# Moving one more attention step ahead of each expert pass (the BEFORE and BETWEEN schedule constants)

A Trainium2 kernel in raw Bass, reviewed for correctness before it was run.

## The reference

~~~python
import numpy as np
import jax
import jax.numpy as jnp
def _softmax(x, axis=-1):
    return jax.nn.softmax(x, axis=axis)
def _gelu(x):
    return jax.nn.gelu(x, approximate=True)
def _silu(x):
    return jax.nn.silu(x)
def _sigmoid(x):
    return jax.nn.sigmoid(x)
def _layernorm(x, axis=-1, eps=1e-05):
    m = jnp.mean(x, axis=axis, keepdims=True)
    v = jnp.var(x, axis=axis, keepdims=True)
    return (x - m) / jnp.sqrt(v + eps)
def _scatter_add(tgt, idx, src, axis=0):
    return tgt.at[idx].add(src)
def _segment_sum(src, seg, n):
    return jax.ops.segment_sum(src, seg, n)
kernel_name = 'mk_recurrent_d1_jaxref_r8_c5c083'
def setup_inputs(seed: int=0):
    np.random.seed(seed)
    _w = jnp.asarray
    def _L0_attn_setup():
        import jax, jax.numpy as jnp
        import numpy as np
        INV_SQRT2 = 0.7071067811865476
        def _haar_wavedec(x, level):
            details = []
            a = x
            for _ in range(level):
                e, o = (a[:, :, 0::2, :], a[:, :, 1::2, :])
                details.append((e - o) * INV_SQRT2)
                a = (e + o) * INV_SQRT2
            return [a] + details[::-1]
        def _haar_idwt_step(a, d):
            e = (a + d) * INV_SQRT2
            o = (a - d) * INV_SQRT2
            B, H, Lh, Dh = a.shape
            return jnp.stack([e, o], axis=3).reshape(B, H, 2 * Lh, Dh)
        key = jax.random.key(seed)
        ks = jax.random.split(key, 6)
        B, L, D, H, M = (8, 512, 128, 16, 3)
        Dh = D // H
        return {'query': jax.random.normal(ks[0], (B, L, D), jnp.float32), 'W_qkv': jax.random.normal(ks[1], (3 * D, D), jnp.float32) * 0.02, 'b_qkv': jnp.zeros((3 * D,), jnp.float32), 'W_out': jax.random.normal(ks[2], (D, D), jnp.float32) * 0.02, 'b_out': jnp.zeros((D,), jnp.float32), 'weight_q': jax.random.normal(ks[3], (H, M, Dh), jnp.float32), 'weight_v': jax.random.normal(ks[4], (H, M, Dh), jnp.float32)}
    _L0_attn_in = _L0_attn_setup()
    def _L0_ffn_setup():
        import jax, jax.numpy as jnp
        import numpy as np
        D = 128
        E = 8
        H = 256
        TOP_K = 2
        ALPHA = 0.5
        LN_EPS = 1e-05
        def _experts_all(x, W1, b1, W2, b2):
            h = jax.nn.relu(jnp.einsum('bld,edh->eblh', x, W1) + b1[:, None, None, :])
            return jnp.einsum('eblh,ehd->ebld', h, W2) + b2[:, None, None, :]
        def _selected_expert(x, expert_idx, W1, b1, W2, b2):
            oh = jax.nn.one_hot(expert_idx, E, dtype=x.dtype)
            return jnp.einsum('ebld,ble->bld', _experts_all(x, W1, b1, W2, b2), oh)
        def _layer_norm(x, gamma, beta):
            mu = jnp.mean(x, axis=-1, keepdims=True)
            var = jnp.mean(jnp.square(x - mu), axis=-1, keepdims=True)
            return (x - mu) * jax.lax.rsqrt(var + LN_EPS) * gamma + beta
        key = jax.random.key(seed)
        ks = jax.random.split(key, 8)
        x = jax.random.normal(ks[0], (2, 256, D), dtype=jnp.float32)
        gate_W = jax.random.normal(ks[1], (D, E), dtype=jnp.float32) * 0.02
        gate_b = jnp.zeros((E,), dtype=jnp.float32)
        W1 = jax.random.normal(ks[2], (E, D, H), dtype=jnp.float32) * 0.02
        b1 = jnp.zeros((E, H), dtype=jnp.float32)
        W2 = jax.random.normal(ks[3], (E, H, D), dtype=jnp.float32) * 0.02
        b2 = jnp.zeros((E, D), dtype=jnp.float32)
        ln_gamma = jnp.ones((D,), dtype=jnp.float32)
        ln_beta = jnp.zeros((D,), dtype=jnp.float32)
        return {'x': x, 'gate_W': gate_W, 'gate_b': gate_b, 'W1': W1, 'b1': b1, 'W2': W2, 'b2': b2, 'ln_gamma': ln_gamma, 'ln_beta': ln_beta}
    _L0_ffn_in = _L0_ffn_setup()
    _d = {'L0_attn_query': _L0_attn_in['query'], 'L0_attn_W_qkv': _L0_attn_in['W_qkv'], 'L0_attn_b_qkv': _L0_attn_in['b_qkv'], 'L0_attn_W_out': _L0_attn_in['W_out'], 'L0_attn_b_out': _L0_attn_in['b_out'], 'L0_attn_weight_q': _L0_attn_in['weight_q'], 'L0_attn_weight_v': _L0_attn_in['weight_v'], 'L0_ffn_gate_W': _L0_ffn_in['gate_W'], 'L0_ffn_gate_b': _L0_ffn_in['gate_b'], 'L0_ffn_W1': _L0_ffn_in['W1'], 'L0_ffn_b1': _L0_ffn_in['b1'], 'L0_ffn_W2': _L0_ffn_in['W2'], 'L0_ffn_b2': _L0_ffn_in['b2'], 'L0_ffn_ln_gamma': _L0_ffn_in['ln_gamma'], 'L0_ffn_ln_beta': _L0_ffn_in['ln_beta']}
    _x0 = _d['L0_attn_query']
    _d['L0_attn_query'] = jax.random.normal(jax.random.fold_in(jax.random.key(seed), 1), (16, 256, 128), dtype=_x0.dtype)
    del _x0
    return _d
def reference(L0_attn_query, L0_attn_W_qkv, L0_attn_b_qkv, L0_attn_W_out, L0_attn_b_out, L0_attn_weight_q, L0_attn_weight_v, L0_ffn_gate_W, L0_ffn_gate_b, L0_ffn_W1, L0_ffn_b1, L0_ffn_W2, L0_ffn_b2, L0_ffn_ln_gamma, L0_ffn_ln_beta):
    def _L0_attn_ref(query, W_qkv, b_qkv, W_out, b_out, weight_q, weight_v):
        import jax, jax.numpy as jnp
        import numpy as np
        INV_SQRT2 = 0.7071067811865476
        def _haar_wavedec(x, level):
            details = []
            a = x
            for _ in range(level):
                e, o = (a[:, :, 0::2, :], a[:, :, 1::2, :])
                details.append((e - o) * INV_SQRT2)
                a = (e + o) * INV_SQRT2
            return [a] + details[::-1]
        def _haar_idwt_step(a, d):
            e = (a + d) * INV_SQRT2
            o = (a - d) * INV_SQRT2
            B, H, Lh, Dh = a.shape
            return jnp.stack([e, o], axis=3).reshape(B, H, 2 * Lh, Dh)
        B, L, D = query.shape
        H, M, Dh = weight_q.shape
        qkv = query @ W_qkv.T + b_qkv
        q = qkv[..., :D].reshape(B, L, H, Dh).transpose(0, 2, 1, 3)
        v = qkv[..., 2 * D:].reshape(B, L, H, Dh).transpose(0, 2, 1, 3)
        cq = _haar_wavedec(q, M)
        cv = _haar_wavedec(v, M)
        prod = []
        for j in range(M):
            wq = weight_q[None, :, j, None, :]
            wv = weight_v[None, :, j, None, :]
            prod.append(cq[j] * wq * (cv[j] * wv))
        prod.append(cq[M] * cv[M])
        a = prod[0]
        for d in prod[1:]:
            a = _haar_idwt_step(a, d)
        out = a.transpose(0, 2, 1, 3).reshape(B, L, D)
        return out @ W_out.T + b_out
    def _L0_ffn_ref(x, gate_W, gate_b, W1, b1, W2, b2, ln_gamma, ln_beta):
        import jax, jax.numpy as jnp
        import numpy as np
        D = 128
        E = 8
        H = 256
        TOP_K = 2
        ALPHA = 0.5
        LN_EPS = 1e-05
        def _experts_all(x, W1, b1, W2, b2):
            h = jax.nn.relu(jnp.einsum('bld,edh->eblh', x, W1) + b1[:, None, None, :])
            return jnp.einsum('eblh,ehd->ebld', h, W2) + b2[:, None, None, :]
        def _selected_expert(x, expert_idx, W1, b1, W2, b2):
            oh = jax.nn.one_hot(expert_idx, E, dtype=x.dtype)
            return jnp.einsum('ebld,ble->bld', _experts_all(x, W1, b1, W2, b2), oh)
        def _layer_norm(x, gamma, beta):
            mu = jnp.mean(x, axis=-1, keepdims=True)
            var = jnp.mean(jnp.square(x - mu), axis=-1, keepdims=True)
            return (x - mu) * jax.lax.rsqrt(var + LN_EPS) * gamma + beta
        residual = x
        gate_logits = jnp.einsum('bld,de->ble', x, gate_W) + gate_b
        gate_weights = jax.nn.softmax(gate_logits, axis=-1)
        topk_vals, topk_idx = jax.lax.top_k(gate_weights, TOP_K)
        boost = jax.lax.stop_gradient(x)
        outs = []
        for i in range(TOP_K):
            eo = _selected_expert(boost, topk_idx[:, :, i], W1, b1, W2, b2)
            outs.append(eo)
            if i < TOP_K - 1:
                boost = boost + ALPHA * jax.lax.stop_gradient(eo)
        fused = sum((topk_vals[:, :, i:i + 1] * outs[i] for i in range(TOP_K)))
        return _layer_norm(residual + fused, ln_gamma, ln_beta)
    x = L0_attn_query
    xn = _layernorm(x, axis=-1)
    s = _L0_attn_ref(xn, L0_attn_W_qkv, L0_attn_b_qkv, L0_attn_W_out, L0_attn_b_out, L0_attn_weight_q, L0_attn_weight_v)
    g = _silu(_L0_ffn_ref(xn, L0_ffn_gate_W, L0_ffn_gate_b, L0_ffn_W1, L0_ffn_b1, L0_ffn_W2, L0_ffn_b2, L0_ffn_ln_gamma, L0_ffn_ln_beta))
    x = x + s * g
    return x
_drawn_inputs = setup_inputs
def setup_inputs(seed=0):
    import zlib
    import numpy as np
    out = dict(_drawn_inputs(seed))
    spreads = {'L0_attn_b_qkv': (0.0, 0.8),
     'L0_attn_b_out': (0.0, 0.1),
     'L0_ffn_gate_b': (0.0, 0.8),
     'L0_ffn_b1': (0.0, 0.8),
     'L0_ffn_b2': (0.0, 0.8),
     'L0_ffn_ln_gamma': (1.0, 0.6),
     'L0_ffn_ln_beta': (0.0, 0.8)}
    factors = {'L0_attn_W_qkv': 6.238,
     'L0_attn_W_out': 5.361,
     'L0_attn_weight_q': 7.125,
     'L0_attn_weight_v': 6.673,
     'L0_ffn_gate_W': 8.0,
     'L0_ffn_W1': 8.0,
     'L0_ffn_W2': 8.0}
    for name, (base, spread) in spreads.items():
        noise = np.random.default_rng([zlib.crc32(name.encode()), seed]).standard_normal(out[name].shape)
        drawn = base * np.exp(spread * noise) if base else spread * noise
        out[name] = jnp.asarray(drawn.astype(out[name].dtype))
    for name, factor in factors.items():
        out[name] = (out[name] * factor).astype(out[name].dtype)
    return out
~~~

## The kernel before

This version passed the check below.

Parts that the change does not touch are left out, as marked.

~~~python
from contextlib import ExitStack
import numpy as np
import concourse.bass as bass
from concourse import mybir
F32 = mybir.dt.float32
BF16 = mybir.dt.bfloat16
I32 = mybir.dt.int32
U32 = mybir.dt.uint32
ALU = mybir.AluOpType
ACT = mybir.ActivationFunctionType
AX_X = mybir.AxisListType.X
P = 128
E = 8
H = 256
TOKENS = 16 * 256
TILES = TOKENS // P
GT = 8
GROUPS = TILES // GT
ST = 4
STEPS = TILES // ST
K = 2
REG = TOKENS + P
ROWS = (E + 1) * REG
EXPERT_TILES = TILES - 1 + E
RING = 8
NORM_V = (5, 2, 2, 2)
BEFORE = 4
BETWEEN = 5
LN_GROUPS = ((0, 1), (1, GROUPS))
PAIR = 2
TABLE = 48
PADS = 12
W1_COLS = H + 2
ROW1 = P + 4
ROW2 = 2 * P + 2
NOWHERE = 1.0e6
EPS = 1e-5
C1 = 0.7071067811865476
def haar_matrix():
    c = np.float32(C1)
    m = np.zeros((P, P), np.float32)
    for k in range(P // 8):
        m[8 * k:8 * k + 8, k] = c * c * c
        m[8 * k:8 * k + 4, 16 + k] = c * c * c
        m[8 * k + 4:8 * k + 8, 16 + k] = -c * c * c
    for k in range(P // 4):
        m[4 * k:4 * k + 2, 32 + k] = c * c
        m[4 * k + 2:4 * k + 4, 32 + k] = -c * c
    for k in range(P // 2):
        m[2 * k, 64 + k] = c
        m[2 * k + 1, 64 + k] = -c
    return m
LEVELS = ((0, 16), (16, 32), (32, 64), (64, 128))
def consts():
    pad1 = np.zeros((P, ROW1), np.float32)
    pad1[:, P] = pad1[:, P + 3] = NOWHERE
    pad2 = np.zeros((P, ROW2), np.float32)
    pad2[:, 2 * P + 1] = NOWHERE
    p, t = np.arange(P), np.arange(TILES)
    line = np.concatenate([np.arange(E), np.tile(np.arange(E) * REG, K),
                           np.tril(np.ones((E, E))).ravel(), np.arange(EXPERT_TILES)]).astype(np.float32)
    square = {"identity": np.eye(P), "haar": haar_matrix(), "before": np.triu(np.ones((P, P)), 1),
              "tok": t[None, :] * P + p[:, None], "lines": np.tile(line, (P, 1))}
    return {"consts": np.concatenate([np.asarray(v, np.float32) for v in square.values()], axis=1),
            "haar_t": np.ascontiguousarray(haar_matrix().T), "pad1": pad1, "pad2": pad2}
def build(nc, io, out):
    ctx = ExitStack()
    with ctx:
        def sb(name, shape, dt=F32):
            return ctx.enter_context(nc.sbuf_tensor(name, shape, dt))
        def sem(name):
            return ctx.enter_context(nc.semaphore(name))
        rows1_dram = nc.dram_tensor("rows1", [ROWS, ROW1], F32).ap()
        rows2_dram = nc.dram_tensor("rows2", [ROWS, ROW2], F32).ap()
        z_dram = nc.dram_tensor("z_by_token", [TOKENS, P], F32).ap()
        b2_dram = nc.dram_tensor("b2_parts", [3, E, P], BF16).ap()
        wq, wv, wo = (sb(n, [P, P]) for n in ("wq", "wv", "wo"))
        vectors_bc = sb("vectors_bc", [P, 3 * P])
        bo_bc, gamma_bc, beta_bc = (vectors_bc[:, n * P:(n + 1) * P] for n in range(3))
        gw = sb("gw", [P, E])
        gb_bc = sb("gb_bc", [P, E])
        att_cols = sb("att_cols", [P, 8])
        att_scale = sb("att_scale", [P, 6])
        haar_t = sb("haar_t_sb", [P, P])
        before = sb("before_sb", [P, P], BF16)
        ones = sb("ones", [P, P], BF16)
        LINE = E + K * E + E * E + EXPERT_TILES
        consts_sb = sb("consts_sb", [P, 3 * P + TILES + LINE])
        ident, haar, before_f = (consts_sb[:, n * P:(n + 1) * P] for n in range(3))
        tok = consts_sb[:, 3 * P:3 * P + TILES]
        lines = consts_sb[:, 3 * P + TILES:]
        iota_e = lines[:, 0:E]
        region = lines[:, E:E + K * E]
        tril = lines[:, E + K * E:E + K * E + E * E]
        iota_t = lines[:, E + K * E + E * E:]
        pad1, pad2 = sb("pad1_sb", [P, ROW1]), sb("pad2_sb", [P, ROW2])
        eps_col = sb("eps_col", [P, 1])
        warm = sb("warm", [P, 1])
        w2 = sb("w2_sb", [P, E * 2 * P])
        w1_all = sb("w1_all", [P, E * W1_COLS])
        w1 = [sb(f"w1_{j}", [P, W1_COLS]) for j in range(2 * PAIR)]
        b2_row = sb("b2_row", [E, P])
        b2_rest = sb("b2_rest", [E, 2, P])
        b2_part = sb("b2_part", [E, 3, P], BF16)
        b2 = sb("b2_sb", [P, E * P], BF16)
        x = sb("x", [P, TILES * P])
        s = sb("s", [P, TILES * P])
        rows = [sb(f"rows_{b}", [P, GT, ROW1]) for b in range(GROUPS)]
        slot1 = [sb(f"slot1_{b}", [P, GT], I32) for b in range(GROUPS)]
        stats = sb("stats", [P, TILES, 6])
        moments = sb("moments", [P, TILES, 2])
        dev = sb("dev", [P, TILES])
        rstd = sb("rstd", [P, TILES])
        shift = sb("shift", [P, TILES])
        xt = [sb(f"xt_{u}", [P, ST * P]) for u in range(2)]
        hx = [sb(f"hx_{n}", [P, ST * P]) for n in range(STEPS)]
        logits = sb("logits", [P, GT, E])
        top = sb("top", [P, GT, 8])
        top_at = sb("top_at", [P, GT, 8], U32)
        onehot = sb("onehot", [P, GT, K, E], BF16)
        shifted = sb("shifted", [P, GT, E + 1])
        expd = sb("expd", [P, GT, E + 1])
        total = sb("total", [P, GT])
        places = sb("places", [P, GT, K * E])
        chosen = sb("chosen", [P, GT, K, E])
        slots = sb("slots", [P, GT, K])
        carry = sb("carry", [P, K * E])
        qw = [sb(f"qw_{b}", [P, ST * P]) for b in range(2)]
        prod = [sb(f"prod_{b}", [P, ST * P]) for b in range(2)]
        y_sb = [sb(f"y_sb_{b}", [P, ST * P]) for b in range(2)]
        counts = sb("counts", [1, K * E])
        counts_i = sb("counts_i", [1, K * E], I32)
        n_tiles = sb("n_tiles", [1, K * E])
        tri = sb("tri", [1, K, E, E])
        ends = sb("ends", [1, K, E])
        past = sb("past", [1, K, EXPERT_TILES, E])
        past_n = sb("past_n", [1, K, EXPERT_TILES, E])
        t_expert = sb("t_expert", [1, K, EXPERT_TILES])
        t_start = sb("t_start", [1, K, EXPERT_TILES])
        t_row = sb("t_row", [1, K, EXPERT_TILES])
        table_row = sb("table_row", [1, K * TABLE], I32)
        table_expert = sb("table_expert", [1, K * TABLE], I32)
        pad_at = sb("pad_at", [1, K * PADS], I32)
        row_in = [sb(f"row_in_{j}", [P, ROW2]) for j in range(RING)]
        row_out = [sb(f"row_out_{j}", [P, ROW2]) for j in range(RING)]
        place = [sb(f"place_{j}", [P, 1], I32) for j in range(RING)]
        et = [sb(f"et_{b}", [P, P]) for b in range(2)]
        hid = [sb(f"hid_{b}", [P, 2 * P]) for b in range(2)]
        res = [sb(f"res_{b}", [P, P]) for b in range(2)]
        cent = [sb(f"cent_{b}", [P, P]) for b in range(4)]
        st2 = [sb(f"st2_{b}", [P, 6]) for b in range(2)]
        mv2 = [sb(f"mv2_{b}", [P, 2]) for b in range(2)]
        std2 = [sb(f"std2_{b}", [P, 1]) for b in range(2)]
        rstd2 = [sb(f"rstd2_{b}", [P, 1]) for b in range(2)]
        z = sb("z", [P, TILES * P])
        bank = [ctx.enter_context(nc.psum_tensor(f"bank{i}", [P, 512], F32)) for i in range(8)]
        ps_x, ps_lg, ps_rk, ps_q, ps_v, ps_y, ps_s = bank[0:2], bank[2], bank[3], bank[4], bank[5], bank[6], bank[7]
        ps_t, ps_h, ps_o = bank[0:2], bank[2:4], bank[4:6]
        x_in = [sem(f"x_in_{g}") for g in range(GROUPS + 1)]
        const_in = sem("const_in")
        att_in = sem("att_in")
        late_in = sem("late_in")
        b_in = sem("b_in")
        zeroed = sem("zeroed")
        set_up = sem("set_up")
        b_parts = sem("b_parts")
        b_stored = sem("b_stored")
        b_loaded = sem("b_loaded")
        stats_done = sem("stats_done")
        moments_done = sem("moments_done")
        dev_done = sem("dev_done")
        rstd_done = sem("rstd_done")
        shift_done = sem("shift_done")
        xn_done = sem("xn_done")
        xn_act = sem("xn_act")
        gate_in = sem("gate_in")
        gate_bias_in = sem("gate_bias_in")
        xt_psum = sem("xt_psum")
        xt_sbuf = sem("xt_sbuf")
        logits_psum = sem("logits_psum")
        logits_sbuf = sem("logits_sbuf")
        top_done = sem("top_done")
        top_at_done = sem("top_at_done")
        onehot_done = sem("onehot_done")
        shifted_done = sem("shifted_done")
        exp_done = sem("exp_done")
        total_done = sem("total_done")
        weight1_done = sem("weight1_done")
        rank_psum = sem("rank_psum")
        places_done = sem("places_done")
        carry_done = sem("carry_done")
        chosen_done = sem("chosen_done")
        slots_done = sem("slots_done")
        meta_done = sem("meta_done")
        sent = [[sem(f"sent_{b}_{t}") for t in range(GT)] for b in range(GROUPS)]
        hx_psum = sem("hx_psum")
        hx_sbuf = sem("hx_sbuf")
        q_psum = sem("q_psum")
        v_psum = sem("v_psum")
        qw_done = sem("qw_done")
        prod_done = sem("prod_done")
        y_psum = sem("y_psum")
        y_sbuf = sem("y_sbuf")
        s_psum = sem("s_psum")
        s_sbuf = sem("s_sbuf")
        table_step = sem("table_step")
        table_done = sem("table_done")
        pads_known = sem("pads_known")
        pads1 = sem("pads1")
        pads2 = sem("pads2")
        class Pass:
            def __init__(self, k):
                self.k = k
                self.rows_in = [sem(f"p{k}_rows_in_{j}") for j in range(RING)]
                self.sent = [sem(f"p{k}_sent_{j}") for j in range(RING)]
                self.et_psum = sem(f"p{k}_et_psum")
                self.et_sbuf = sem(f"p{k}_et_sbuf")
                self.hid_psum = sem(f"p{k}_hid_psum")
                self.hid_sbuf = sem(f"p{k}_hid_sbuf")
                self.o_psum = sem(f"p{k}_o_psum")
                self.o_read = sem(f"p{k}_o_read")
                self.row_done = sem(f"p{k}_row_done")
                self.row_read = self.row_done if k == 0 else sem(f"p{k}_row_read")
                self.scattering = sem(f"p{k}_scattering")
                if k == 1:
                    self.stats = sem(f"p{k}_stats")
                    self.moments = sem(f"p{k}_moments")
                    self.std = sem(f"p{k}_std")
# ... lines 229 to 354 left out
        def _(pe):
# ... lines 356 to 448 left out
            pe.wait_ge(att_in, 16 * 6)
            for n in range(BEFORE):
                attention(n)
            pe.wait_ge(b_loaded, 16)
            pe.wait_ge(late_in, 16 * 5)
            pe.wait_ge(prod_done, BEFORE)
            pe.wait_ge(hx_sbuf, BEFORE + GROUPS)
            for ps in passes:
                def turn_rows(turn, j):
# ... lines 458 to 474 left out
                if ps.k == 1:
                    pe.wait_ge(passes[0].o_read, EXPERT_TILES)
                    for n in range(BEFORE, BETWEEN):
                        attention(n)
                    pe.wait_ge(prod_done, BETWEEN)
                    pe.wait_ge(hx_sbuf, min(BETWEEN + GROUPS, STEPS))
                pe.wait_ge(table_done, ps.k + 1)
                first = entries(pe, table_expert, ps.k, 0, 4)
# ... lines 483 to 502 left out
            pe.wait_ge(passes[1].o_read, EXPERT_TILES)
            for n in range(BETWEEN, STEPS + 1):
                attention(n)
        @block.scalar
        def _(act):
# ... lines 508 to 578 left out
            act.wait_ge(set_up, 4)
            for n in range(BEFORE):
                attention(n)
            act.wait_ge(late_in, 16 * 5)
            act.wait_ge(table_done, 1)
            for ps in passes:
# ... lines 585 to 602 left out
                if ps.k == 1:
                    for n in range(BEFORE, BETWEEN):
                        attention(n)
                    act.wait_ge(table_done, 2)
# ... lines 607 to 624 left out
                if ps.k == 1:
                    for t in range(EXPERT_TILES - 2, EXPERT_TILES):
                        deviation(t, t % RING)
            for n in range(BETWEEN, STEPS + 1):
                attention(n)
            act.activation(warm[:, :], eps_col[:, 0:1], ACT.Silu)
# ... lines 631 to 634 left out
        def _(dve):
# ... lines 636 to 800 left out
            tile_table(0)
            for n in range(2, BEFORE):
                attention(n)
            tile_table(1)
# ... lines 805 to 818 left out
            tiles(dve, RING, EXPERT_TILES, step1)
            for n in range(BEFORE, BETWEEN):
                attention(n)
            ps2 = passes[1]
# ... lines 823 to 868 left out
            for n in (t - 2, t - 1):
                invert(n, n % RING)
                finish(n, n % RING)
            for n in range(BETWEEN, STEPS + 1):
                attention(n)
            dve.wait_ge(s_sbuf, STEPS)
# ... lines 875 to 881 left out
def kernel(L0_attn_query, L0_attn_W_qkv, L0_attn_b_qkv, L0_attn_W_out, L0_attn_b_out, L0_attn_weight_q,
# ... lines 883 to 902 left out
    io = {n: nc.dram_tensor(f"in_{n}", v.shape, mybir.dt.from_np(v.dtype), kind="ExternalInput").ap()
          for n, v in arrays.items()}
    out = nc.dram_tensor("out", (16, 256, P), F32, kind="ExternalOutput").ap()
# ... lines 906 to 909 left out
~~~

## The change

The kernel interleaves eight pipelined attention steps with two passes over the routed expert tiles. The change raises `BEFORE` from 4 to 5 and `BETWEEN` from 5 to 6. Five attention steps then run before the first expert pass, one runs between the passes, and the rest run after the second. The aim is to give the engines more useful work while the routing tables, scatters and gathers of the expert path are in flight, without changing any arithmetic.

~~~diff
--- before.py
+++ after.py
@@ -23,10 +23,10 @@
 ROWS = (E + 1) * REG
 EXPERT_TILES = TILES - 1 + E
 RING = 8
 NORM_V = (5, 2, 2, 2)
-BEFORE = 4
-BETWEEN = 5
+BEFORE = 5
+BETWEEN = 6
 LN_GROUPS = ((0, 1), (1, GROUPS))
 PAIR = 2
 TABLE = 48
 PADS = 12
~~~

## The check

The check is the build for the chip, then a run in the instruction-level simulator with its race detector on. The run must end, and the outputs must be finite and agree with the reference within bounds. The ways it can end:

A. it passes
B. a data race: two accesses to the same memory (SBUF, PSUM or DRAM) that nothing orders, a PSUM bank conflict among them
C. a semaphore race: a wait that different increments can meet, or an increment or clear that is not ordered with a wait and can change what the wait sees
D. deadlock or hang: instructions wait on each other for ever, whether the build finds the cycle, the simulator stops, or the run times out
E. NaN or inf turns up in an output or on the way
F. wrong values: finite, but they differ from the reference by more than the check allows
G. a read of memory that was never written or still holds another tile's data, or an access out of bounds
H. the build refuses the kernel: no space, an operand or instruction that the hardware rules do not allow, or a check of the builder such as low-precision accumulation
I. the chip stops the program with an error

## The review, before the run

**Constants.** `TILES` = 4096/128 = 32, `GT` = 8 gives `GROUPS` = 4, and `ST` = 4 gives `STEPS` = 8. Only `BEFORE` (4 to 5) and `BETWEEN` (5 to 6) move, so every use of them needs checking.

**Loop coverage.** PE and ACT run `range(BEFORE)`, `range(BEFORE, BETWEEN)` and `range(BETWEEN, STEPS + 1)`, which become 0..4, 5 and 6..8. DVE shows `range(2, BEFORE)` between `tile_table(0)` and `tile_table(1)`, then the same two later ranges. Its first two steps must come earlier, in code not shown. Each engine still covers steps 0..8 once and in order. The split falls in the same place on all three, so the attention handshakes stay paired.

**Buffers of the attention steps.** `qw`, `prod` and `y_sb` are double-buffered and indexed by step. Their order inside `attention` does not depend on where the expert pass is inserted. `hx` has one buffer per step, so moving a step earlier reuses nothing there.

**PSUM handover.** The expert pass reuses banks 0 to 5: `ps_t, ps_h, ps_o = bank[0:2], bank[2:4], bank[4:6]`. These overlap `ps_x`, `ps_lg`, `ps_rk`, `ps_q` and `ps_v`. Before its first pass PE waits on `prod_done` and `hx_sbuf`, so that the attention readers have left the banks. `pe.wait_ge(prod_done, BEFORE)` now asks for 5. DVE runs `attention(4)` before pass 0, so that count is reachable. Before pass 1, `prod_done` must reach 6, and `attention(5)` supplies it.

**The doubtful wait.** `pe.wait_ge(hx_sbuf, BEFORE + GROUPS)` asked for 4 + 4 = 8 and now asks for 5 + 4 = 9.

- The threshold reads as one Haar product per group in the routing phase (4), plus one more per attention step.
- There are only `STEPS` = 8 Haar outputs: `hx = [sb(f"hx_{n}", ...) for n in range(STEPS)]`. Step n would produce `hx[n + 4]`, so n = 3 fills the last one, and `attention(4)` has nothing left to copy.
- The sibling wait before the second pass is written `min(BETWEEN + GROUPS, STEPS)`. At the old `BETWEEN` = 5 the unclamped sum was already 9, so the author had to clamp it to 8. The first wait has no clamp. It was right only because 4 + 4 does not exceed `STEPS`.

With `hx_sbuf` ending at 8, PE stops at this wait before its first expert transpose. No later code can add a ninth increment. PE's own remaining work lies behind the wait, and `hx` has no ninth buffer to fill.

ACT and DVE then enter pass 0 and wait for PE products such as `et_psum` and `hid_psum`, which never come. The scatters and the second pass wait behind them. The run cannot end.

**Other failures considered.** If the wait could pass, waiting for a larger count would only add ordering, so it opens no PSUM conflict. Moving `attention(4)` ahead of pass 0 keeps the engines' relative order, and no race is visible before the stall. SBUF and semaphore allocation do not depend on the two constants. Shapes, dtypes and numerics are untouched. `attention` bodies are not shown, so the single-increment-per-step reading of `hx_sbuf` rests on the two thresholds and the buffer count, which agree.

**Least trusted place:** `pe.wait_ge(hx_sbuf, BEFORE + GROUPS)`.

Chances: A 5%, B 2%, C 1%, D 89%, E 0.5%, F 1%, G 1%, H 0.5%, I 0%.

Forecast: D.

## The result

The version deadlocked.

~~~text
DeadlockException: Deadlock detected!
simulate(): machine quiescent with 18 timeline(s) still parked — deadlock:
  core 0 I-1303: parked on SemWait { wait: SyncWait { sync_type: semaphore, id: 173, ant_name: Some("hx_sbuf"), wait_mode: sem_ge_imm, wait_value: Some(9), wait_reg: None }, receive_overhead_ns: 12 }
  core 0 I-2565: parked on SemWait { wait: SyncWait { sync_type: semaphore, id: 203, ant_name: Some("p0_et_psum"), wait_mode: sem_ge_imm, wait_value: Some(1), wait_reg: None }, receive_overhead_ns: 8 }
  core 0 I-3525: parked on SemWait { wait: SyncWait { sync_type: semaphore, id: 207, ant_name: Some("p0_o_psum"), wait_mode: sem_ge_imm, wait_value: Some(1), wait_reg: None }, receive_overhead_ns: 7 }
  core 0 I-3526: parked on DeviceAcquire { device: Engine { engine: DVE, component: WAIT_STAGE }, role: OTHER, parts: DeviceParts { mask: 65535, mode: 0 } }
  core 0 I-3527: parked on DeviceAcquire { device: Engine { engine: DVE, component: WAIT_STAGE }, role: OTHER, parts: DeviceParts { mask: 65535, mode: 0 } }
  core 0 I-3528: parked on DeviceAcquire { device: Engine { engine: DVE, component: WAIT_STAGE }, role: OTHER, parts: DeviceParts { mask: 65535, mode: 0 } }
  core 0 I-3530: parked on DeviceAcquire { device: Engine { engine: DVE, component: WAIT_STAGE }, role: OTHER, parts: DeviceParts { mask: 65535, mode: 0 } }
  core 0 I-3531: parked on DeviceAcquire { device: Engine { engine: DVE, component: WAIT_STAGE }, role: OTHER, parts: DeviceParts { mask: 65535, mode: 0 } }
  core 0 I-3532: parked on DeviceAcquire { device: Engine { engine: DVE, component: WAIT_STAGE }, role: OTHER, parts: DeviceParts { mask: 65535, mode: 0 } }
  core 0 I-3533: parked on DeviceAcquire { device: Engine { engine: DVE, component: WAIT_STAGE }, role: OTHER, parts: DeviceParts { mask: 65535, mode: 0 } }
  core 0 I-3535: parked on DeviceAcquire { device: Engine { engine: DVE, component: WAIT_STAGE }, role: OTHER, parts: DeviceParts { mask: 65535, mode: 0 } }
  core 0 I-3540: parked on DeviceAcquire { device: Engine { engine: DVE, component: ISSUE_QUEUE }, role: OTHER, parts: DeviceParts { mask: 65535, mode: 0 } }
  core 0 I-4160: parked on SemWait { wait: SyncWait { sync_type: semaphore, id: 209, ant_name: Some("p0_row_done"), wait_mode: sem_ge_reg, wait_value: None, wait_reg: Some("SP_tmp_327") }, receive_overhead_ns: 0 }
  core 0 I-4300: parked on DeviceAcquire { device: Engine { engine: Activation, component: WAIT_STAGE }, role: OTHER, parts: DeviceParts { mask: 65535, mode: 0 } }
  core 0 I-817: parke
~~~

## The repair

A later version passed the same check. Against the failing version:

~~~diff
--- before.py
+++ after.py
@@ -18,20 +18,20 @@
 GROUPS = TILES // GT
 ST = 4
 STEPS = TILES // ST
 K = 2
 REG = TOKENS + P
 ROWS = (E + 1) * REG
 EXPERT_TILES = TILES - 1 + E
 RING = 8
 NORM_V = (5, 2, 2, 2)
-BEFORE = 5
-BETWEEN = 6
+BEFORE = 4
+BETWEEN = 4
 LN_GROUPS = ((0, 1), (1, GROUPS))
 PAIR = 2
 TABLE = 48
 PADS = 12
 W1_COLS = H + 2
 ROW1 = P + 4
 ROW2 = 2 * P + 2
 NOWHERE = 1.0e6
 EPS = 1e-5
~~~

## Why

The line that stops is `pe.wait_ge(hx_sbuf, BEFORE + GROUPS)`, which stands on PE after its first attention steps and before `for ps in passes:`. `GROUPS` is 32/8 = 4. With `BEFORE = 4` the line asks for 8, and with `BEFORE = 5` it asks for 9. The tool shows that number: I-1303 is parked on `hx_sbuf` with `wait_value: Some(9)`. Of the waits printed above, no other `hx_sbuf` wait can have the value 9, because the second-pass wait is `min(BETWEEN + GROUPS, STEPS)`, at most 8.

The code printed above points to a total of eight. `STEPS` is 32/4 = 8, `hx` has one buffer per step (`for n in range(STEPS)`), and the other wait is clamped to `STEPS`. The first wait has no clamp, and 4 + 4 met the limit exactly. Raising `BEFORE` by one pushed it past.

In code order on PE, the waits on `b_loaded`, `late_in` and `prod_done` come first, then this one, then the expert passes. PE stopped at the fourth, so the first three were met, including `prod_done >= 5`. All of PE's expert work lies behind the stuck wait.

The other parked waits follow from that. DVE runs `for n in range(2, BEFORE)` and `tile_table(1)`, then the tile steps of pass 0. The wait for `p0_o_psum` (value 1) is followed by a column of parked DVE instructions, which fits a DVE held at the first output of pass 0. `p0_et_psum` (value 1) waits for the first transposed rows. `p0_row_done`, waited for through a register whose name begins with SP, waits for finished rows. None of these can come before PE enters pass 0. So there is one wait that no increment meets, with the other engines queued behind it; a ring of mutual waits is not needed to explain the message.

In the repair, `BEFORE = 4` is the cure: the sum is 8 again, the value that the version before the change also waited for and passed with. It removes the impossible count. It leaves the line unclamped, so any larger `BEFORE` would meet it again.

`BETWEEN = 4` has nothing to do with this deadlock. The version before the change passed with 5, and the second-pass `hx_sbuf` wait is 8 for 4, 5 or 6. With 4 the middle loops `range(BEFORE, BETWEEN)` are empty, and the steps they held go to the last loop.

A small change that would keep `BEFORE = 5` and remove the count of 9 is `min(BEFORE + GROUPS, STEPS)` on the first wait (not run). Whether the rest of that schedule then passes is not known.

The message does not print the value that `hx_sbuf` had reached, and the lines that increment it are left out. A ninth increment placed in a later attention step, behind the stall, would park the same way. The buffer count and the clamp speak against it.

## On a chip

A chip would very likely hang here too, since the semaphore never reaches 9 and the engine would wait until the execution timeout. This rests on the code and on the Trainium skill's "Debugging Trainium Hangs", which names unsatisfiable semaphore waits as a cause of hangs at the kernel level; no chip run is shown.

## The review in hindsight

The review was right in letter and cause. The deciding step was to put numbers into both `hx_sbuf` waits and compare them with the size of the counted thing: 5 + 4 = 9 against eight `hx` buffers, with the second wait clamped by `min(BETWEEN + GROUPS, STEPS)` and the first not.

Its check that `prod_done` at 5 was reachable is borne out, since PE got past that wait and parked on the next. Its prediction that the other engines would enter pass 0 and wait for PE products is borne out by `p0_et_psum` and `p0_o_psum`. It also named `hid_psum` as an example; the printed part of the message does not show that one parked.

It stated that the increments end at 8, and said openly that this was read from the thresholds and the buffer count because the `attention` bodies were not shown. That is still the standing of the claim after the run.

## What to carry to other kernels

When a schedule constant changes, put the new number into every semaphore threshold built from it and compare the result with the number of increments that can occur while the waiting engine is still held at that wait. A sum that equals the limit exactly before the change breaks at the first increase. If two waits on one semaphore have the same form and only one is clamped with `min`, check the other at its limit.
